# A change to a kernel

A Trainium2 kernel in Tile for eight cores. Each change is traced through the code before it is run; then its result is given, and at the end why.

## The inputs

From the reference program:

~~~python
kernel_name = 'mk_flamingo_gated_d1_seqx_r8_91030b'
~~~

The reference program's inputs, by name, type and shape, before any split over the cores:

~~~text
x: bfloat16 [16, 256, 128]
ctx_512: bfloat16 [16, 1601, 64]
g_xattn: bfloat16 [1]
g_ffn: bfloat16 [1]
L0_xattn_Wk: bfloat16 [128, 128]
L0_xattn_bk: bfloat16 [128]
L0_xattn_Wq: bfloat16 [128, 128]
L0_xattn_bq: bfloat16 [128]
L0_xattn_Wv: bfloat16 [128, 128]
L0_xattn_bv: bfloat16 [128]
L0_xattn_Wck: bfloat16 [64, 128]
L0_xattn_bck: bfloat16 [128]
L0_xattn_Wcq: bfloat16 [128, 128]
L0_xattn_bcq: bfloat16 [128]
L0_xattn_Wcv: bfloat16 [64, 128]
L0_xattn_bcv: bfloat16 [128]
L0_xattn_Wp: bfloat16 [128, 128]
L0_xattn_bp: bfloat16 [128]
L0_ffn_rw1: bfloat16 [128, 512]
L0_ffn_rb1: bfloat16 [512]
L0_ffn_rw2: bfloat16 [512, 8]
L0_ffn_rb2: bfloat16 [8]
L0_ffn_w1: bfloat16 [8, 128, 512]
L0_ffn_b1: bfloat16 [8, 512]
L0_ffn_w2: bfloat16 [8, 512, 128]
L0_ffn_b2: bfloat16 [8, 128]
~~~

## The kernel

This version passes the check below. Lines that stand in the diff are not repeated here, as marked.

~~~python
import contextlib
from collections import deque
import concourse.bass as bass
import concourse.tile as tile
from concourse import mybir
BF = mybir.dt.bfloat16
F32 = mybir.dt.float32
I32 = mybir.dt.int32
ALU = mybir.AluOpType
ACT = mybir.ActivationFunctionType
AX = mybir.AxisListType
PSUM = bass.MemoryType.PSUM
MESH = ("core_a", "core_b", "hbm")
H, D, C, T = 16, 8, 128, 256
NB = 2
UB = 12
LAG = 2
SC = 1.0 / (8.0 ** 0.5)
def input_shard_spec():
    return {"x": (MESH, None, None), "ctx_512": (MESH, None, None)}
def kernel(tc, ins, outs):
    nc = tc.nc
    out = outs[0]
    V, S, G, PE, SP = nc.vector, nc.scalar, nc.gpsimd, nc.tensor, nc.sync
    with contextlib.ExitStack() as st:
# ... lines 26 to 36 stand in the diff
            n, w = slots[bank]
            lo = (turn[bank] % n) * w
            turn[bank] += 1
            cols = 1
            for d in shape[1:]:
                cols *= d
            ap = banks[bank][0:shape[0], lo:lo + w]
            if dt != F32:
                ap = ap.bitcast(dt)
            ap = ap[:, 0:cols]
            if len(shape) == 3:
                ap = ap.rearrange("p (a b) -> p a b", b=shape[2])
            elif len(shape) == 4:
                ap = ap.rearrange("p (a b c) -> p a b c", b=shape[2], c=shape[3])
            return ap
        def bg_tile(shape, dt, name):
            return carve("bg", shape, dt)
        def acc_tile(shape, dt, name):
            return carve("acc", shape, dt)
        x_sb = cp.tile([128, 4, C], BF, name="x_sb")
        x_v = ins["x"][:].rearrange("b s c -> (b s) c").rearrange("(t p) c -> p t c", p=128)
        ctx = [cp.tile([128, 13, 64], BF, name=f"ctx{b}") for b in range(NB)]
        Wckv = cp.tile([128, 256], BF, name="Wckv")
        def load_ctx(b, eng):
            eng.dma_start(out=ctx[b][:, 0:12, :], in_=ins["ctx_512"][b, 0:1536, :].rearrange("(p k) c -> p k c", k=12))
        def load_ctx_tail(b, eng):
            eng.dma_start(out=ctx[b][0:65, 12, :], in_=ins["ctx_512"][b, 1536:1601, :])
        def load_w(nm, eng, rows=128, cols=128):
            t = cp.tile([rows, cols], BF, name="w_" + nm)
            eng.dma_start(out=t[:], in_=ins[nm][:, :])
            return t
        def load_col(nm, eng):
# ... lines 69 to 76 stand in the diff
        bck = load_col("L0_xattn_bck", SP)
        bcq = load_col("L0_xattn_bcq", SP)
        load_ctx_tail(0, SP)
        for hf in range(2):
            SP.dma_start(out=Wckv[64 * hf:64 * hf + 64, 128:256], in_=ins["L0_xattn_Wcv"][:, :])
        SP.dma_start(out=x_sb[:, 1:4, :], in_=x_v[:, 1:4, :])
        Wq = load_w("L0_xattn_Wq", SP)
        bq = load_col("L0_xattn_bq", SP)
        Wk = load_w("L0_xattn_Wk", SP)
        bk = load_col("L0_xattn_bk", SP)
        Wv = load_w("L0_xattn_Wv", SP)
        load_ctx(1, SP)
        load_ctx_tail(1, SP)
        Wp = load_w("L0_xattn_Wp", SP)
        bv = load_col("L0_xattn_bv", SP)
        bcv = load_col("L0_xattn_bcv", SP)
        g2 = cp.tile([128, 2], BF, name="g2")
        SP.dma_start(out=g2[:, 0:1], in_=ins["g_xattn"][:].unsqueeze(0).broadcast_to([128, 1]))
        SP.dma_start(out=g2[:, 1:2], in_=ins["g_ffn"][:].unsqueeze(0).broadcast_to([128, 1]))
        bp = cp.tile([1, 128], BF, name="bp")
        SP.dma_start(out=bp[:], in_=ins["L0_xattn_bp"][:].unsqueeze(0))
        rb2 = cp.tile([1, 8], BF, name="rb2")
# ... lines 99 to 128 stand in the diff
        v9s = cp.tile([128, 4, H, 9], BF, name="v9s")
        v9t = [cp.tile([128, 8, 2, 9], BF, name=f"v9t{b}") for b in range(NB)]
        v9l = [cp.tile([16, H, 9], BF, name=f"v9l{b}") for b in range(NB)]
        G.memset(v9c[0][:, :, :, 8:9], 1.0)
        for b in range(NB):
            G.memset(v9t[b][:], 0.0)
            for u in range(2):
# ... lines 136 to 149 stand in the diff
                sts = wk.tile([128, 6], F32, name=tagp + "st", tag="st")
                V.bn_stats(out=sts[:], in_=src(t))
                V.bn_aggr(out=mv[:, t, :], in_=sts[:])
            var = wk.tile([128, n], F32, name=tagp + "var", tag="var")
            V.tensor_scalar(out=var[:], in0=mv[:, :, 1], scalar1=1e-5, scalar2=None, op0=ALU.add)
            y = wk.tile([128, n], F32, name=tagp + "y", tag="y")
            V.tensor_scalar(out=y[:].bitcast(I32), in0=var[:].bitcast(I32), scalar1=1, scalar2=None, op0=ALU.logical_shift_right)
            V.tensor_scalar(out=y[:].bitcast(I32), in0=y[:].bitcast(I32), scalar1=-1, scalar2=0x5F3759DF, op0=ALU.mult, op1=ALU.add)
            tmp = wk.tile([128, n], F32, name=tagp + "tmp", tag="tmp")
            for _ in range(2):
                V.tensor_mul(out=tmp[:], in0=y[:], in1=y[:])
                V.scalar_tensor_tensor(out=tmp[:], in0=tmp[:], scalar=-0.5, in1=var[:], op0=ALU.mult, op1=ALU.mult)
                V.scalar_tensor_tensor(out=y[:], in0=tmp[:], scalar=1.5, in1=y[:], op0=ALU.add, op1=ALU.mult)
            for t in range(n):
                V.tensor_scalar(out=dst(t), in0=src(t), scalar1=mv[:, t, 0:1], scalar2=y[:, t:t + 1], op0=ALU.subtract, op1=ALU.mult)
        xn = cp.tile([128, 4, C], BF, name="xn")
        xT = cp.tile([128, 512], BF, name="xT")
        bias_f = {}
        def fcol(nm, col):
            t = cp.tile([128, 1], F32, name="f_" + nm)
            V.tensor_copy(out=t[:], in_=col[:])
            bias_f[nm] = t
        kT = cp.tile([128, 512], BF, name="kT")
        qT = cp.tile([128, 512], BF, name="qT")
# ... lines 174 to 193 stand in the diff
        Pm = [cp.tile([16, 256], BF, name=f"Pm{b}") for b in range(NB)]
        def copy(eng, out, in_):
            if eng is S:
# ... lines 197 to 245 stand in the diff
            S.activation(out=Pm[b][:], in_=p[:], func=ACT.Exp, scale=SC)
# ... lines 247 to 258 stand in the diff
            V.tensor_add(out=bs[:], in0=bv[:], in1=bcv[:])
            p = bg_tile([1, 128], F32, "pcr")
            PE.matmul(p[:], bs[:], Wp[:], start=True, stop=True)
            V.tensor_add(out=crow[:], in0=p[:], in1=bp[:])
        x2 = cp.tile([128, 4, C], F32, name="x2")
        xn2 = cp.tile([128, 4, C], BF, name="xn2")
        x2T = [cp.tile([128, 128], BF, name=f"x2T{t}") for t in range(4)]
        ysc = {}
        def normalise(t, kind, acc):
            rec = wk.tile([128, H], F32, name="rec", tag="rec")
            V.reciprocal(out=rec[:], in_=acc[:, :, 8])
            y = wk.tile([128, H, 8], F32, name="y" + kind, tag="y" + kind)
# ... lines 271 to 294 stand in the diff
            bgq.append((fn, args, label))
        def pump(n):
            for _ in range(n):
                if not bgq:
                    return
                fn, args, label = bgq.popleft()
                fn(*args)
                if label:
                    done.add(label)
# ... lines 304 to 372 stand in the diff
            sl = ([(t, "s0", 0, h) for h in range(H)] if t % 2 else []) + [(t, "sd", 0, h) for h in range(H)]
            cl = [(t, "c", j, h) for j in range(12) for h in range(H)] + [(t, "x", 0, h) for h in range(8)]
            blocks += cl + sl if t == 0 else sl + cl
        left = {}
        for t, kind, j, h in blocks:
            k = (t, "s" if kind[0] == "s" else "c")
            left[k] = left.get(k, 0) + 1
        accs = {}
# ... lines 381 to 387 stand in the diff
                accs[t, k] = acc
            return accs[t, k]
        def scores(unit):
            s = sc_tile("s")
            i = 0
            while i < len(unit):
                t, kind, j, h = unit[i]
                b = t // 2
                n = 1
                while i + n < len(unit) and (i + n) % 4 and unit[i + n] == (t, kind, j, h + n):
                    n += 1
                if kind == "c":
                    need(f"cross{t}")
                    PE.matmul(s[:, i:i + n, :], ckT[b][:, j * 128:j * 128 + 128], cqbd[t][:, h:h + n, :], start=True, stop=True)
                elif kind == "x":
                    need(f"tail{b}")
                    for u in range(2):
                        PE.matmul(s[64 * u:64 * u + 64, i:i + n, :], ckT[b][:, 1536:1600], cqbd[t][:, 8 * u + h:8 * u + h + n, :], start=True, stop=True)
                else:
                    need(f"self{t}")
                    k0 = b * T if kind == "s0" else t * 128
                    PE.matmul(s[:, i:i + n, :], kT[:, k0:k0 + 128], qbd[t][:, h:h + n, :], start=True, stop=True)
                i += n
            return s
        def mask(unit, P):
            i = 0
            while i < len(unit):
                n = 1
                if unit[i][1] == "sd":
                    while i + n < len(unit) and unit[i + n][1] == "sd":
                        n += 1
                    G.affine_select(out=P[:, i:i + n, :], in_=P[:, i:i + n, :], pattern=[[0, n], [1, 128]], compare_op=ALU.is_ge, fill=0.0, base=0, channel_multiplier=-1)
                i += n
        def pvs(unit, P):
            for i, (t, kind, j, h) in enumerate(unit):
                b = t // 2
                k = "s" if kind[0] == "s" else "c"
                acc = get_acc(t, k)
                if kind == "c":
                    PE.matmul(acc[:, h, :], P[:, i, :], v9c[b][:, j, h, :], start=False, stop=False, skip_group_check=True)
                elif kind == "x":
                    PE.matmul(acc.rearrange("p (u h) d -> p u h d", u=2)[:, :, h, :], P[:, i, :], v9t[b][:, h], start=False, stop=False, skip_group_check=True)
                else:
                    kt = 2 * b if kind == "s0" else t
                    PE.matmul(acc[:, h, :], P[:, i, :], v9s[:, kt, h, :], start=False, stop=False, skip_group_check=True)
                left[t, k] -= 1
                if left[t, k] == 0:
                    normalise(t, k, acc)
                    if left[t, "c"] == 0 and left[t, "s"] == 0:
                        need("crow")
                        if t < 3:
                            for f in reversed(chain(t)):
                                bgq.appendleft((f, (), None))
        units = [blocks[i:i + UB] for i in range(0, len(blocks), UB)]
        pend = deque()
        for ui, unit in enumerate(units):
            s = scores(unit)
            n = len(unit)
            P = pp.tile([128, UB, 128], BF, name="P", tag="P")
            S.activation(out=P[:, 0:n, :], in_=s[:, 0:n, :], func=ACT.Exp, scale=SC)
            mask(unit, P)
# ... lines 449 to 455 stand in the diff
                    pvs(*pend.popleft())
# ... lines 457 to 521 stand in the diff
            with tc.collective(replica_groups=[list(range(8))], shared_outs=[every[:]], sems=1) as cc:
                (recv,) = cc.sems
                cc.remote_dma_broadcast_einops(every[:], out_sb[:, t0:t0 + n, :].rearrange("p t c -> p (t c)"), remote_sem=recv, repeat="R p f -> S p R f")
# ... lines 525 to 535 stand in the diff
~~~

## The check

Each version is built for the chip and then run in the instruction-level simulator with its race detector on. The run must end, and the outputs must be finite and agree with the reference within bounds. A version can fail by a data race, a semaphore race, a deadlock, NaN or inf, wrong values, a read of memory that it has not written, or a refusal by the build. The simulator fills memory that was never written with NaN and refuses most reads of bytes that still belong to an earlier tile. Tile gives a tile its slot at its first write; tiles of one tag take their slots in the order in which the code first writes them, while other ready work may be reordered; a deadlock over slots is found when the kernel is built.

## Change 1, to the kernel above

~~~diff
--- before.py
+++ after.py
@@ -26,11 +26,13 @@
         cp = st.enter_context(tc.tile_pool(name="const", bufs=1))
         wk = st.enter_context(tc.tile_pool(name="work", bufs=2))
         pp = st.enter_context(tc.tile_pool(name="probs", bufs=6))
-        ps = st.enter_context(tc.tile_pool(name="ps", bufs=2, space=PSUM))
+        hp = st.enter_context(tc.tile_pool(name="hp", bufs=6))
         pa = st.enter_context(tc.tile_pool(name="pa", bufs=1, space=PSUM))
         banks = {nm: pa.tile([128, 512], F32, name=nm) for nm in ("acc", "bg")}
         turn = {"acc": 0, "bg": 0}
-        slots = {"acc": (3, 160), "bg": (2, 256)}
+        slots = {"acc": (3, 160), "bg": (1, 512)}
+        ps_stack = contextlib.ExitStack()
+        ps = ps_stack.enter_context(tc.tile_pool(name="ps", bufs=2, space=PSUM))
         def sc_tile(name):
             return ps.tile([128, UB, 128], F32, name=name, tag="sc")
         def carve(bank, shape, dt):
@@ -69,8 +71,11 @@
             t = cp.tile([128, 1], BF, name="c_" + nm)
             eng.dma_start(out=t[:], in_=ins[nm][:].unsqueeze(1))
             return t
-        S.dma_start(out=x_sb[:, 0, :], in_=x_v[:, 0, :])
+        SP.dma_start(out=x_sb[:, 0, :], in_=x_v[:, 0, :])
         load_ctx(0, SP)
+        warm = cp.tile([128, 1], F32, name="warm")
+        V.memset(warm[:], 0.0)
+        S.activation(out=warm[:], in_=warm[:], func=ACT.Exp)
         S.dma_start(out=Wckv[0:64, 0:128], in_=ins["L0_xattn_Wck"][:, :])
         S.dma_start(out=Wckv[64:128, 0:128], in_=ins["L0_xattn_Wck"][:, :])
         Wcq = load_w("L0_xattn_Wcq", SP)
@@ -99,30 +104,28 @@
         SP.dma_start(out=rb2[:], in_=ins["L0_ffn_rb2"][:].unsqueeze(0))
         b2 = cp.tile([8, 128], BF, name="b2")
         SP.dma_start(out=b2[:], in_=ins["L0_ffn_b2"][:, :])
-        brow = cp.tile([1, 9, 512], BF, name="brow")
-        SP.dma_start(out=brow[:, 0:8, :], in_=ins["L0_ffn_b1"][:, :].unsqueeze(0))
-        SP.dma_start(out=brow[:, 8, :], in_=ins["L0_ffn_rb1"][:].unsqueeze(0))
         w1raw = cp.tile([128, 9, 512], BF, name="w1raw")
+        w127 = cp.tile([128, 9, 512], BF, name="w127")
         SP.dma_start(out=w1raw[:, 8, :], in_=ins["L0_ffn_rw1"][:, :])
+        SP.dma_start(out=w127[:, 8, :], in_=ins["L0_ffn_rw1"][127:128, :].broadcast_to([128, 512]))
         SP.dma_start(out=w1raw[:, 0:8, :], in_=ins["L0_ffn_w1"][:].rearrange("e c h -> c e h"))
+        SP.dma_start(out=w127[:, 0:8, :], in_=ins["L0_ffn_w1"][:].rearrange("e c h -> c e h")[127:128].broadcast_to([128, 8, 512]))
         w2 = cp.tile([128, 8, 4, C], BF, name="w2")
-        SP.dma_start(out=w2[:], in_=ins["L0_ffn_w2"][:].rearrange("e (p k) c -> p e k c", k=4))
+        for e in range(8):
+            SP.dma_start(out=w2[:, e], in_=ins["L0_ffn_w2"][e].rearrange("(k p) c -> p k c", p=128))
         rw2 = cp.tile([128, 4, 8], BF, name="rw2")
-        SP.dma_start(out=rw2[:], in_=ins["L0_ffn_rw2"][:].rearrange("(p k) e -> p k e", k=4))
-        ident = cp.tile([128, 128], BF, name="ident")
-        G.memset(ident[:], 1.0)
-        G.affine_select(out=ident[:], in_=ident[:], pattern=[[-1, 128]], compare_op=ALU.is_equal, fill=0.0, base=0, channel_multiplier=1)
-        warm = cp.tile([128, 1], F32, name="warm")
-        V.memset(warm[:], 0.0)
-        S.activation(out=warm[:], in_=warm[:], func=ACT.Exp)
+        SP.dma_start(out=rw2[:], in_=ins["L0_ffn_rw2"][:].rearrange("(k p) e -> p k e", p=128))
         hmask = cp.tile([128, H], F32, name="hmask")
-        V.memset(hmask[:], 1.0)
+        G.memset(hmask[:], 1.0)
         G.affine_select(out=hmask[:], in_=hmask[:], pattern=[[-8, H]], compare_op=ALU.is_ge, fill=0.0, base=0, channel_multiplier=1)
         G.affine_select(out=hmask[:], in_=hmask[:], pattern=[[8, H]], compare_op=ALU.is_ge, fill=0.0, base=7, channel_multiplier=-1)
         hm = cp.tile([128, H, 128], BF, name="hm")
         V.tensor_copy(out=hm[:], in_=hmask[:].unsqueeze(2).broadcast_to([128, H, 128]))
-        zer = cp.tile([128, 144], BF, name="zer")
-        G.memset(zer[:], 0.0)
+        ident = cp.tile([128, 128], BF, name="ident")
+        V.memset(ident[:], 1.0)
+        G.affine_select(out=ident[:], in_=ident[:], pattern=[[-1, 128]], compare_op=ALU.is_equal, fill=0.0, base=0, channel_multiplier=1)
+        zer = cp.tile([128, 512], BF, name="zer")
+        V.memset(zer[:], 0.0)
         ones1 = cp.tile([1, 128], BF, name="ones1")
         G.memset(ones1[:], 1.0)
         v9c = [cp.tile([128, 12, H, 9], BF, name=f"v9c{b}") for b in range(NB)]
@@ -136,14 +139,6 @@
                 G.memset(v9t[b][64 * u:64 * u + 64, :, u, 8:9], 1.0)
         G.memset(v9s[:, :, :, 8:9], 1.0)
         G.memset(v9c[1][:, :, :, 8:9], 1.0)
-        e127 = cp.tile([1, 128], BF, name="e127")
-        G.memset(e127[:], 0.0)
-        G.memset(e127[:, 127:128], 1.0)
-        TT = cp.tile([128, 128], BF, name="TT")
-        G.memset(TT[:], 0.0)
-        G.affine_select(out=TT[:], in_=TT[:], pattern=[[0, 128]], compare_op=ALU.not_equal, fill=-1.0, base=-127, channel_multiplier=1)
-        G.tensor_add(out=TT[:], in0=TT[:], in1=ident[:])
-        G.memset(TT[:, 127:128], 0.0)
         def layer_norm(src, dst, n, tagp):
             mv = wk.tile([128, n, 2], F32, name=tagp + "mv", tag="mv")
             for t in range(n):
@@ -174,20 +169,22 @@
         cqT = cp.tile([128, 512], BF, name="cqT")
         cqbd = [cp.tile([128, H, 128], BF, name=f"cqbd{t}") for t in range(4)]
         qbd = [cp.tile([128, H, 128], BF, name=f"qbd{t}") for t in range(4)]
-        def transpose_x(t):
-            p = bg_tile([128, 128], BF, "ptx")
-            PE.transpose(out=p[:], in_=xn[:, t, :], identity=ident[:])
-            V.tensor_copy(out=xT[:, t * 128:(t + 1) * 128], in_=p[:])
+        def transpose_x(t0, n):
+            p = bg_tile([128, n * 128], BF, "ptx")
+            for t in range(t0, t0 + n):
+                PE.transpose(out=p[:, (t - t0) * 128:(t - t0 + 1) * 128], in_=xn[:, t, :], identity=ident[:])
+            V.tensor_copy(out=xT[:, t0 * 128:(t0 + n) * 128], in_=p)
         def proj(W, bias, dst, lo, n):
-            p = bg_tile([128, 256], F32, "pproj")
+            p = bg_tile([128, 512], F32, "pproj")
             PE.matmul(p[:, 0:n], W[:], xT[:, lo:lo + n], start=True, stop=True)
             V.tensor_scalar(out=dst[:, lo:lo + n], in0=p[:, 0:n], scalar1=bias_f[bias][:], scalar2=None, op0=ALU.add)
         def blockdiag(dst, src, t, h0, n):
             V.tensor_tensor(out=dst[t][:, h0:h0 + n, :], in0=src[:, t * 128:(t + 1) * 128].unsqueeze(1).broadcast_to([128, n, 128]), in1=hm[:, h0:h0 + n, :], op=ALU.mult)
-        def vproj(t):
-            p = bg_tile([128, H, 8], F32, "pv")
-            PE.matmul(p[:].rearrange("p h d -> p (h d)"), xT[:, t * 128:(t + 1) * 128], Wv[:], start=True, stop=True)
-            V.tensor_copy(out=v9s[:, t, :, 0:8], in_=p[:])
+        def vproj():
+            p = bg_tile([128, 4, 128], F32, "pv")
+            for t in range(4):
+                PE.matmul(p[:, t, :], xT[:, t * 128:(t + 1) * 128], Wv[:], start=True, stop=True)
+            V.tensor_copy(out=v9s[:, :, :, 0:8], in_=p.rearrange("p t (h d) -> p t h d", d=8))
         cT = [cp.tile([128, 7, 128], BF, name=f"cT{b}") for b in range(NB)]
         ckT = [cp.tile([128, 1601], BF, name=f"ckT{b}") for b in range(NB)]
         klbd = [cp.tile([128, H], BF, name=f"klbd{b}") for b in range(NB)]
@@ -197,49 +194,52 @@
                 S.copy(out=out, in_=in_)
             else:
                 eng.tensor_copy(out=out, in_=in_)
-        def ctx_tr(b, m0, n, pt, eng):
-            for m in range(m0, m0 + n):
-                PE.transpose(out=pt[:, m - m0, :], in_=ctx[b][:, 2 * m:2 * m + 2, :].rearrange("p k c -> p (k c)"), identity=ident[:])
-            copy(eng, cT[b][:, m0:m0 + n, :], pt[:, 0:n, :])
-        def ctx_tr_tail(b, eng):
+        def ctx_tr(b, pt, eng):
+            for m in range(6):
+                PE.transpose(out=pt[:, m, :], in_=ctx[b][:, 2 * m:2 * m + 2, :].rearrange("p k c -> p (k c)"), identity=ident[:])
+            if b:
+                PE.transpose(out=pt[0:64, 6, 0:65], in_=ctx[b][0:65, 12, :], identity=ident[0:65, 0:65])
+            copy(eng, cT[b][:, 0:6, :], pt[:, 0:6, :])
+            if b:
+                copy(eng, cT[b][0:64, 6, 0:65], pt[0:64, 6, 0:65])
+        def ctx_k(b, lo, hi, p, eng):
+            a = lo
+            while a < hi:
+                hf, m = divmod(a, 6)
+                w = min(4, hi - a, 6 - m)
+                PE.matmul(p[:, (a - lo) * 128:(a - lo + w) * 128], Wckv[64 * hf:64 * hf + 64, 0:128], cT[b][64 * hf:64 * hf + 64, m:m + w, :], start=True, stop=True)
+                a += w
+            o = ckT[b][:, lo * 128:hi * 128]
+            if eng is S:
+                S.activation(out=o, in_=p[:, 0:(hi - lo) * 128], func=ACT.Identity, bias=bias_f["bck"][:])
+            else:
+                V.tensor_scalar(out=o, in0=p[:, 0:(hi - lo) * 128], scalar1=bias_f["bck"][:], scalar2=None, op0=ALU.add)
+        def ctx_v(b, j0):
+            p = bg_tile([128, 4, 128], F32, "pcv")
+            for j in range(j0, j0 + 4):
+                hf, m = divmod(j, 6)
+                PE.matmul(p[:, j - j0, :], cT[b][64 * hf:64 * hf + 64, m, :], Wckv[64 * hf:64 * hf + 64, 128:256], start=True, stop=True)
+            V.tensor_copy(out=v9c[b][:, j0:j0 + 4, :, 0:8], in_=p.rearrange("p j (h d) -> p j h d", d=8))
+        def ctx_tr_tail(b):
             pt = bg_tile([128, 128], BF, "ptt")
             PE.transpose(out=pt[0:64, 0:65], in_=ctx[b][0:65, 12, :], identity=ident[0:65, 0:65])
-            copy(eng, cT[b][0:64, 6, 0:65], pt[0:64, 0:65])
-        def ctx_k(b, hf, m0, n, p, eng):
-            for a in range(m0, m0 + n, 4):
-                w = min(4, m0 + n - a)
-                PE.matmul(p[:, (a - m0) * 128:(a - m0 + w) * 128], Wckv[64 * hf:64 * hf + 64, 0:128], cT[b][64 * hf:64 * hf + 64, a:a + w, :], start=True, stop=True)
-            o = ckT[b][:, hf * 768 + m0 * 128: hf * 768 + (m0 + n) * 128]
-            if eng is S:
-                S.activation(out=o, in_=p[:, 0:n * 128], func=ACT.Identity, bias=bias_f["bck"][:])
-            else:
-                V.tensor_scalar(out=o, in0=p[:, 0:n * 128], scalar1=bias_f["bck"][:], scalar2=None, op0=ALU.add)
-        def ctx_k_tail(b):
-            p = bg_tile([128, 256], F32, "pkt")
+            V.tensor_copy(out=cT[b][0:64, 6, 0:65], in_=pt[0:64, 0:65])
+        def ctx_tail(b):
+            cl = wk.tile([64, 16], BF, name="cl", tag="cl")
+            V.tensor_copy(out=cl[:], in_=cT[b][0:64, 6, 64:65].broadcast_to([64, 16]))
+            p = bg_tile([128, 512], F32, "ptail")
             PE.matmul(p[:, 0:65], Wckv[0:64, 0:128], cT[b][0:64, 6, 0:65], start=True, stop=True)
+            for hf in range(2):
+                PE.matmul(p[64 * hf:64 * hf + 64, 128:256], cT[b][0:64, 6, 0:64], Wckv[0:64, 128:256], start=True, stop=True)
+            PE.matmul(p[0:16, 256:384], cl[:], Wckv[0:64, 128:256], start=True, stop=True)
             V.tensor_scalar(out=ckT[b][:, 1536:1601], in0=p[:, 0:65], scalar1=bias_f["bck"][:], scalar2=None, op0=ALU.add)
+            for u in range(2):
+                V.tensor_copy(out=v9t[b][64 * u:64 * u + 64, :, u, 0:8], in_=p[64 * u:64 * u + 64, 128 + 64 * u:192 + 64 * u].rearrange("p (h d) -> p h d", d=8))
+            V.tensor_tensor(out=v9l[b][:, :, 0:8], in0=p[0:16, 256:384].rearrange("p (h d) -> p h d", d=8), in1=ident[0:16, 0:16].unsqueeze(2).broadcast_to([16, H, 8]), op=ALU.mult)
+            V.tensor_copy(out=v9l[b][:, :, 8], in_=ident[0:16, 0:16])
             klf = wk.tile([128, 1], F32, name="klf", tag="klf")
             V.tensor_copy(out=klf[:], in_=ckT[b][:, 1600:1601])
             V.tensor_scalar(out=klbd[b][:], in0=hmask[:], scalar1=klf[:], scalar2=None, op0=ALU.mult)
-        def ctx_v(b, j0, n):
-            p = bg_tile([128, 2, H, 8], F32, "pcv")
-            for j in range(j0, j0 + n):
-                hf, m = divmod(j, 6)
-                PE.matmul(p[:, j - j0].rearrange("p h d -> p (h d)"), cT[b][64 * hf:64 * hf + 64, m, :], Wckv[64 * hf:64 * hf + 64, 128:256], start=True, stop=True)
-            V.tensor_copy(out=v9c[b][:, j0:j0 + n, :, 0:8], in_=p[:, 0:n])
-        def ctx_v_tail(b):
-            p = bg_tile([128, 2, H, 8], F32, "pcvt")
-            for hf in range(2):
-                PE.matmul(p[64 * hf:64 * hf + 64, 0].rearrange("p h d -> p (h d)"), cT[b][0:64, 6, 0:64], Wckv[0:64, 128:256], start=True, stop=True)
-            for u in range(2):
-                V.tensor_copy(out=v9t[b][64 * u:64 * u + 64, :, u, 0:8], in_=p[64 * u:64 * u + 64, 0, 8 * u:8 * u + 8, :])
-        def ctx_last(b):
-            cl = wk.tile([64, 16], BF, name="cl", tag="cl")
-            V.tensor_copy(out=cl[:], in_=cT[b][0:64, 6, 64:65].broadcast_to([64, 16]))
-            p = bg_tile([16, H, 8], F32, "pcl")
-            PE.matmul(p[:].rearrange("p h d -> p (h d)"), cl[:], Wckv[0:64, 128:256], start=True, stop=True)
-            V.tensor_tensor(out=v9l[b][:, :, 0:8], in0=p[:], in1=ident[0:16, 0:16].unsqueeze(2).broadcast_to([16, H, 8]), op=ALU.mult)
-            V.tensor_copy(out=v9l[b][:, :, 8], in_=ident[0:16, 0:16])
         def mini(b):
             p = bg_tile([16, 256], F32, "pmini")
             PE.matmul(p[:], klbd[b][:], cqT[:, b * T:(b + 1) * T], start=True, stop=True)
@@ -247,12 +247,12 @@
         tg = cp.tile([128, 2], F32, name="tg")
         def gates():
             S.activation(out=tg[:], in_=g2[:], func=ACT.Tanh)
-        w1p = cp.tile([128, 9, 4, 128], BF, name="w1p")
-        def prep_w1(e, hf):
-            p = bg_tile([128, 256], F32, "pw1")
-            PE.matmul(p[:], TT[:], w1raw[:, e, 256 * hf:256 * hf + 256], start=True, stop=False)
-            PE.matmul(p[:], e127[:], brow[:, e, 256 * hf:256 * hf + 256], start=False, stop=True)
-            V.tensor_copy(out=w1p[:, e, :, 64 * hf:64 * hf + 64], in_=p[:].rearrange("c (p k) -> c k p", k=4))
+        w1p = cp.tile([128, 9, 512], BF, name="w1p")
+        def prep_w1():
+            for e in (8, 0, 1, 2, 3, 4, 5, 6, 7):
+                G.tensor_sub(out=w1p[:, e, :], in0=w1raw[:, e, :], in1=w127[:, e, :])
+            SP.dma_start(out=w1p[127:128, 8, :], in_=ins["L0_ffn_rb1"][:].unsqueeze(0))
+            SP.dma_start(out=w1p[127:128, 0:8, :], in_=ins["L0_ffn_b1"][:, :].unsqueeze(0))
         crow = cp.tile([1, 128], BF, name="crow")
         def prep_crow():
             bs = cp.tile([128, 1], BF, name="bs")
@@ -271,24 +271,29 @@
             V.tensor_mul(out=y[:], in0=acc[:, :, 0:8], in1=rec[:].unsqueeze(2).broadcast_to([128, H, 8]))
             ysc[t, kind] = y
         def chain(t):
+            st_ = {}
             def a():
                 y = wk.tile([128, C], BF, name="yb", tag="yb")
                 V.tensor_add(out=y[:], in0=ysc[t, "c"][:].rearrange("p h d -> p (h d)"), in1=ysc[t, "s"][:].rearrange("p h d -> p (h d)"))
+                st_["y"] = y
+            def b():
                 pt = bg_tile([128, 128], BF, "pty")
-                PE.transpose(out=pt[:], in_=y[:], identity=ident[:])
+                PE.transpose(out=pt, in_=st_["y"][:], identity=ident[:])
                 yT = wk.tile([128, 128], BF, name="yT", tag="yT")
-                V.tensor_copy(out=yT[:], in_=pt[:])
+                V.tensor_copy(out=yT[:], in_=pt)
+                st_["yT"] = yT
+            def c():
                 po = bg_tile([128, 128], F32, "po")
-                PE.matmul(po[:], yT[:], Wp[:], start=True, stop=False)
-                PE.matmul(po[:], ones1[:], crow[:], start=False, stop=True)
-                V.scalar_tensor_tensor(out=x2[:, t, :], in0=po[:], scalar=tg[:, 0:1], in1=x_sb[:, t, :], op0=ALU.mult, op1=ALU.add)
-            def b():
+                PE.matmul(po, st_["yT"][:], Wp[:], start=True, stop=False)
+                PE.matmul(po, ones1[:], crow[:], start=False, stop=True)
+                V.scalar_tensor_tensor(out=x2[:, t, :], in0=po, scalar=tg[:, 0:1], in1=x_sb[:, t, :], op0=ALU.mult, op1=ALU.add)
                 layer_norm(lambda _: x2[:, t, :], lambda _: xn2[:, t, :], 1, f"ln2{t}")
                 V.memset(xn2[:, t, 127:128], 1.0)
+            def d():
                 p2 = bg_tile([128, 128], BF, "pt2")
-                PE.transpose(out=p2[:], in_=xn2[:, t, :], identity=ident[:])
-                V.tensor_copy(out=x2T[t][:], in_=p2[:])
-            return [a, b]
+                PE.transpose(out=p2, in_=xn2[:, t, :], identity=ident[:])
+                V.tensor_copy(out=x2T[t][:], in_=p2)
+            return [a, b, c, lambda: None, lambda: None, d]
         bgq = deque()
         done = set()
         def add(fn, *args, label=None):
@@ -304,69 +309,58 @@
         def need(label):
             while label not in done:
                 pump(1)
+        def keep_warm(n):
+            for _ in range(n):
+                PE.matmul(banks["acc"][:], zer[:, 0:128], zer[:], start=True, stop=True, skip_group_check=True)
         layer_norm(lambda _: x_sb[:, 0, :], lambda _: xn[:, 0, :], 1, "ln1a")
-        pt0 = ps.tile([128, 6, 128], BF, name="pt0", tag="sc")
-        ctx_tr(0, 0, 6, pt0, S)
+        ctx_tr(0, ps.tile([128, 6, 128], BF, name="pt0", tag="sc"), S)
         fcol("bck", bck)
-        ctx_k(0, 0, 0, 6, ps.tile([128, 768], F32, name="pk0", tag="sc"), S)
-        transpose_x(0)
+        ctx_k(0, 0, 6, ps.tile([128, 768], F32, name="pk0", tag="sc"), S)
+        transpose_x(0, 1)
         fcol("bcq", bcq)
         proj(Wcq, "bcq", cqT, 0, 128)
         for h0 in range(0, 16, 4):
             blockdiag(cqbd, cqT, 0, h0, 4)
-        add(ctx_v, 0, 0, 2)
-        add(lambda: ctx_k(0, 1, 0, 2, bg_tile([128, 256], F32, "pkh"), V))
-        add(ctx_v, 0, 2, 2)
-        add(lambda: ctx_k(0, 1, 2, 2, bg_tile([128, 256], F32, "pkh"), V))
-        add(ctx_v, 0, 4, 2)
-        add(lambda: ctx_k(0, 1, 4, 2, bg_tile([128, 256], F32, "pkh"), V))
-        for j in range(6, 12, 2):
-            add(ctx_v, 0, j, 2, label="ctx0" if j == 10 else None)
+        keep_warm(28)
+        def bgk():
+            return bg_tile([128, 512], F32, "pkh")
+        add(ctx_v, 0, 0)
+        add(lambda: ctx_k(0, 6, 10, bgk(), V))
+        add(ctx_v, 0, 4)
+        add(lambda: ctx_k(0, 10, 12, bgk(), V))
+        add(ctx_v, 0, 8, label="ctx0")
         add(lambda: layer_norm(lambda t: x_sb[:, 1 + t, :], lambda t: xn[:, 1 + t, :], 3, "ln1b"))
-        add(ctx_tr_tail, 0, V)
-        add(ctx_k_tail, 0)
-        add(ctx_v_tail, 0)
-        add(ctx_last, 0)
-        for t in range(1, 4):
-            add(transpose_x, t)
-        add(proj, Wcq, "bcq", cqT, 128, 128, label="cq1")
+        add(ctx_tr_tail, 0)
+        add(transpose_x, 1, 3)
+        add(ctx_tail, 0)
+        add(proj, Wcq, "bcq", cqT, 128, 384, label="cq1")
+        add(lambda: [fcol("bq", bq), fcol("bk", bk)])
         add(mini, 0, label="tail0")
-        add(lambda: [fcol("bq", bq), fcol("bk", bk)])
-        add(proj, Wk, "bk", kT, 0, 256)
-        add(proj, Wq, "bq", qT, 0, 256)
+        add(proj, Wk, "bk", kT, 0, 512)
+        add(proj, Wq, "bq", qT, 0, 512)
+        add(vproj)
         for h0 in range(0, 16, 8):
-            add(blockdiag, qbd, qT, 0, h0, 8)
-        add(vproj, 0)
-        add(vproj, 1, label="self0")
+            add(blockdiag, qbd, qT, 0, h0, 8, label="self0" if h0 else None)
         for h0 in range(0, 16, 8):
             add(blockdiag, qbd, qT, 1, h0, 8, label="self1" if h0 else None)
         for h0 in range(0, 16, 8):
             add(blockdiag, cqbd, cqT, 1, h0, 8, label="cross1" if h0 else None)
         add(gates)
         add(prep_crow, label="crow")
-        for m0, n in ((0, 3), (3, 3)):
-            add(lambda m0=m0, n=n: ctx_tr(1, m0, n, bg_tile([128, 4, 128], BF, "ptb"), V))
-        add(ctx_tr_tail, 1, V)
-        for hf in range(2):
-            for m0 in range(0, 6, 2):
-                add(lambda hf=hf, m0=m0: ctx_k(1, hf, m0, 2, bg_tile([128, 256], F32, "pkh"), V))
-                add(ctx_v, 1, hf * 6 + m0, 2)
-        add(ctx_k_tail, 1)
-        add(ctx_v_tail, 1)
-        add(ctx_last, 1, label="ctx1")
-        add(proj, Wcq, "bcq", cqT, 256, 256)
-        add(proj, Wk, "bk", kT, 256, 256)
-        add(proj, Wq, "bq", qT, 256, 256)
+        add(lambda: ctx_tr(1, bg_tile([128, 7, 128], BF, "ptb"), V))
+        add(lambda: ctx_k(1, 0, 4, bgk(), V))
+        add(ctx_v, 1, 0)
+        add(lambda: ctx_k(1, 4, 8, bgk(), V))
+        add(ctx_v, 1, 4)
+        add(lambda: ctx_k(1, 8, 12, bgk(), V))
+        add(ctx_v, 1, 8)
+        add(ctx_tail, 1)
         add(mini, 1, label="tail1")
-        add(vproj, 2)
-        add(vproj, 3)
         for t in (2, 3):
             for nm, dst, src in (("self", qbd, qT), ("cross", cqbd, cqT)):
                 for h0 in range(0, 16, 8):
                     add(blockdiag, dst, src, t, h0, 8, label=f"{nm}{t}" if h0 else None)
-        for e in (8, 0, 1, 2, 3, 4, 5, 6, 7):
-            for hf in range(2):
-                add(prep_w1, e, hf, label="w1" if (e == 7 and hf) else None)
+        add(prep_w1)
         done.add("cross0")
         blocks = []
         for t in range(4):
@@ -381,7 +375,7 @@
         def get_acc(t, k):
             if (t, k) not in accs:
                 acc = acc_tile([128, H, 9], F32, f"acc{k}{t}")
-                PE.matmul(acc[:].rearrange("p h d -> p (h d)"), zer[:, 0:128], zer[:], start=True, stop=True, skip_group_check=True)
+                PE.matmul(acc[:].rearrange("p h d -> p (h d)"), zer[:, 0:128], zer[:, 0:144], start=True, stop=True, skip_group_check=True)
                 if k == "c":
                     need(f"tail{t // 2}")
                     PE.matmul(acc[:].rearrange("p h d -> p (h d)"), Pm[t // 2][:, (t % 2) * 128:(t % 2) * 128 + 128], v9l[t // 2][:].rearrange("p h d -> p (h d)"), start=False, stop=False, skip_group_check=True)
@@ -449,7 +443,7 @@
             pend.append((unit, P))
             if ui == 2:
                 need("ctx0")
-            pump(2)
+            pump(1)
             if len(pend) > (6 if ui < 8 else LAG):
                 pvs(*pend.popleft())
                 if len(pend) > LAG:
@@ -457,65 +451,49 @@
         while pend:
             pvs(*pend.popleft())
         pump(10000)
+        ps_stack.close()
+        fh = st.enter_context(tc.tile_pool(name="fh", bufs=2, space=PSUM))
+        fo = st.enter_context(tc.tile_pool(name="fo", bufs=2, space=PSUM))
         out_sb = cp.tile([128, 4, C], BF, name="out_sb")
         oacc = cp.tile([128, 4, C], F32, name="oacc")
-        def hidden(t, es):
-            p = sc_tile("ph")
-            for i, e in enumerate(es):
+        we = cp.tile([128, 4, 8], F32, name="we")
+        def router(t0, n, hs):
+            pl = banks["acc"][:, 0:8 * n].rearrange("p (t e) -> p t e", e=8)
+            for t in range(n):
                 for k in range(4):
-                    PE.matmul(p[:, 4 * i + k, :], w1p[:, e, k, :], x2T[t][:], start=True, stop=True)
-            h = pp.tile([128, UB, 128], BF, name="hT", tag="P")
-            S.activation(out=h[:], in_=p[:], func=ACT.Silu)
-            return h
-        def router(t, h):
-            pl = acc_tile([128, 8], F32, "pl")
-            for k in range(4):
-                PE.matmul(pl[:], h[:, k, :], rw2[:, k, :], start=(k == 0), stop=False)
-            PE.matmul(pl[:], ones1[:], rb2[:], start=False, stop=True)
-            lg = wk.tile([128, 8], F32, name="lg", tag="lg")
-            V.tensor_copy(out=lg[:], in_=pl[:])
-            mx = wk.tile([128, 8], F32, name="mx", tag="mx")
-            V.max(out=mx[:], in_=lg[:])
-            dd = wk.tile([128, 1], F32, name="dd", tag="dd")
-            V.tensor_sub(out=dd[:], in0=mx[:, 0:1], in1=mx[:, 1:2])
-            th = wk.tile([128, 1], F32, name="th", tag="th")
+                    PE.matmul(pl[:, t, :], hs[t][:, k, :], rw2[:, k, :], start=(k == 0), stop=False)
+                PE.matmul(pl[:, t, :], ones1[:], rb2[:], start=False, stop=True)
+            lg = wk.tile([128, n, 8], F32, name="lg", tag="lg")
+            V.tensor_copy(out=lg[:], in_=pl)
+            mx = wk.tile([128, n, 8], F32, name="mx", tag="mx")
+            for t in range(n):
+                V.max(out=mx[:, t, :], in_=lg[:, t, :])
+            dd = wk.tile([128, n], F32, name="dd", tag="dd")
+            V.tensor_sub(out=dd[:], in0=mx[:, :, 0], in1=mx[:, :, 1])
+            th = wk.tile([128, n], F32, name="th", tag="th")
             S.activation(out=th[:], in_=dd[:], func=ACT.Tanh, scale=0.5)
-            thf = wk.tile([128, 1], F32, name="thf", tag="thf")
+            wa = wk.tile([128, n, 8], F32, name="wa", tag="wa")
+            wb = wk.tile([128, n, 8], F32, name="wb", tag="wb")
+            V.tensor_tensor(out=wa[:], in0=lg[:], in1=mx[:, :, 1:2].broadcast_to([128, n, 8]), op=ALU.is_ge)
+            V.tensor_tensor(out=wb[:], in0=lg[:], in1=mx[:, :, 0:1].broadcast_to([128, n, 8]), op=ALU.is_ge)
+            thf = wk.tile([128, n], F32, name="thf", tag="thf")
             V.tensor_scalar(out=thf[:], in0=th[:], scalar1=tg[:, 1:2], scalar2=None, op0=ALU.mult)
-            p2f = wk.tile([128, 1], F32, name="p2f", tag="p2f")
-            V.tensor_scalar(out=p2f[:], in0=th[:], scalar1=-0.5, scalar2=0.5, op0=ALU.mult, op1=ALU.add)
-            V.tensor_scalar(out=p2f[:], in0=p2f[:], scalar1=tg[:, 1:2], scalar2=None, op0=ALU.mult)
-            wa = wk.tile([128, 8], F32, name="wa", tag="wa")
-            we = wk.tile([128, 8], F32, name="we", tag="we")
-            V.tensor_scalar(out=wa[:], in0=lg[:], scalar1=mx[:, 1:2], scalar2=p2f[:], op0=ALU.is_ge, op1=ALU.mult)
-            V.tensor_scalar(out=we[:], in0=lg[:], scalar1=mx[:, 0:1], scalar2=thf[:], op0=ALU.is_ge, op1=ALU.mult)
-            V.tensor_add(out=we[:], in0=we[:], in1=wa[:])
-            web = wk.tile([128, 8], BF, name="web", tag="web")
-            V.tensor_copy(out=web[:], in_=we[:])
-            pw = acc_tile([8, 128], BF, "pw")
-            PE.transpose(out=pw[:], in_=web[:], identity=ident[:])
-            weT = wk.tile([8, 128], BF, name="weT", tag="weT")
-            V.tensor_copy(out=weT[:], in_=pw[:])
-            pq = acc_tile([128, 128], F32, "pq")
-            PE.matmul(pq[:], weT[:], b2[:], start=True, stop=True)
-            V.tensor_add(out=oacc[:, t, :], in0=pq[:], in1=x2[:, t, :])
-            return we
-        def experts(t, we, items):
-            for g in range(0, len(items), 2):
-                po = bg_tile([128, 2, 128], F32, "poe")
-                for i, (e, h, off) in enumerate(items[g:g + 2]):
-                    for k in range(4):
-                        PE.matmul(po[:, i, :], h[:, off + k, :], w2[:, e, k, :], start=(k == 0), stop=(k == 3))
-                for i, (e, h, off) in enumerate(items[g:g + 2]):
-                    dst = oacc if e < 7 else out_sb
-                    V.scalar_tensor_tensor(out=dst[:, t, :], in0=po[:, i, :], scalar=we[:, e:e + 1], in1=oacc[:, t, :], op0=ALU.mult, op1=ALU.add)
-        def ffn(t):
-            h0 = hidden(t, (8, 0, 1))
-            we = router(t, h0)
-            h1 = hidden(t, (2, 3, 4))
-            experts(t, we, [(0, h0, 4), (1, h0, 8)])
-            h2 = hidden(t, (5, 6, 7))
-            experts(t, we, [(2, h1, 0), (3, h1, 4), (4, h1, 8), (5, h2, 0), (6, h2, 4), (7, h2, 8)])
+            p2f = wk.tile([128, n], F32, name="p2f", tag="p2f")
+            V.tensor_scalar(out=p2f[:], in0=thf[:], scalar1=-0.5, scalar2=htf[:], op0=ALU.mult, op1=ALU.add)
+            V.tensor_tensor(out=wa[:], in0=wa[:], in1=p2f[:].unsqueeze(2).broadcast_to([128, n, 8]), op=ALU.mult)
+            V.tensor_tensor(out=wb[:], in0=wb[:], in1=thf[:].unsqueeze(2).broadcast_to([128, n, 8]), op=ALU.mult)
+            V.tensor_add(out=we[:, t0:t0 + n, :], in0=wa[:], in1=wb[:])
+            web = wk.tile([128, n, 8], BF, name="web", tag="web")
+            V.tensor_copy(out=web[:], in_=we[:, t0:t0 + n, :])
+            pw = banks["acc"][0:8, 0:64 * n].bitcast(BF).rearrange("p (t c) -> p t c", c=128)
+            for t in range(n):
+                PE.transpose(out=pw[:, t, :], in_=web[:, t, :], identity=ident[:])
+            weT = wk.tile([8, n, 128], BF, name="weT", tag="weT")
+            V.tensor_copy(out=weT[:], in_=pw)
+            pq = banks["acc"][:, 0:128 * n].rearrange("p (t c) -> p t c", c=128)
+            for t in range(n):
+                PE.matmul(pq[:, t, :], weT[:, t, :], b2[:], start=True, stop=True)
+            V.tensor_add(out=oacc[:, t0:t0 + n, :], in0=pq, in1=x2[:, t0:t0 + n, :])
         out_v = out[:].rearrange("b s c -> (b s) c").rearrange("(r t p) c -> p r t c", r=8, p=128)
         def gather(t0, n):
             every = cp.tile([128, 8, n * C], BF, name=f"every{t0}")
@@ -525,11 +503,47 @@
                 cc.wait_inc(recv, 16, acquire=[every[:]])
             for t in range(n):
                 SP.dma_start(out=out_v[:, :, t0 + t, :], in_=every[:, :, t * C:(t + 1) * C])
+        htf = cp.tile([128, 1], F32, name="htf")
+        V.tensor_scalar(out=htf[:], in0=tg[:, 1:2], scalar1=0.5, scalar2=None, op0=ALU.mult)
         for f in chain(3):
             f()
-        ffn(0)
-        ffn(1)
-        ffn(2)
-        gather(0, 3)
-        ffn(3)
-        gather(3, 1)
+        seq = [(0, 8), (1, 8), (2, 8)] + [(0, e) for e in range(8)] + [(1, e) for e in range(7)] + [(3, 8)]
+        seq += [(1, 7)] + [(2, e) for e in range(8)] + [(3, e) for e in range(8)]
+        hid = {}
+        outq = deque()
+        pbank = {}
+        def expert_out(t, e):
+            if e % 4 == 0:
+                pbank[t] = fo.tile([128, 4, C], F32, name="poe", tag="poe")
+            po = pbank[t][:, e % 4, :]
+            for k in range(4):
+                PE.matmul(po, hid[t, e][:, k, :], w2[:, e, k, :], start=(k == 0), stop=(k == 3))
+            if e % 2:
+                for ee in (e - 1, e):
+                    dst = oacc if ee < 7 else out_sb
+                    V.scalar_tensor_tensor(out=dst[:, t, :], in0=pbank[t][:, ee % 4, :], scalar=we[:, t, ee:ee + 1], in1=oacc[:, t, :], op0=ALU.mult, op1=ALU.add)
+            if e == 7 and t:
+                gather(*{1: (0, 2), 2: (2, 1), 3: (3, 1)}[t])
+        def retire(items):
+            for t, e in items:
+                if e < 8:
+                    expert_out(t, e)
+                elif t == 2:
+                    router(0, 3, [hid[u, 8] for u in range(3)])
+                elif t == 3:
+                    router(3, 1, [hid[3, 8]])
+        for i in range(0, len(seq), 2):
+            items = seq[i:i + 2]
+            p = fh.tile([128, 8, 128], F32, name="ph", tag="ph")
+            for a, (t, e) in enumerate(items):
+                for k in range(4):
+                    PE.matmul(p[:, 4 * a + k, :], w1p[:, e, k * 128:(k + 1) * 128], x2T[t][:], start=True, stop=True)
+            h = hp.tile([128, 8, 128], BF, name="hT", tag="hT")
+            S.activation(out=h[:], in_=p[:], func=ACT.Silu)
+            for a, (t, e) in enumerate(items):
+                hid[t, e] = h[:, 4 * a:4 * a + 4, :]
+            outq.append(items)
+            if len(outq) > 2:
+                retire(outq.popleft())
+        while outq:
+            retire(outq.popleft())
~~~

### Trace

1. Inventory, in diff order.
- Pools: `hp` (6 bufs) is added. `ps` moves onto `ps_stack`, opened after `pa`. `bg` becomes one slot of 512 columns.
- Loads: x tile 0 moves to SP and `warm` moves earlier. `brow`, `e127` and `TT` go, and `w127` comes. `w2` and `rw2` use `(k p)`. `zer` has 512 columns.
- Helpers: `transpose_x(t0, n)`, `proj` at 512, batched `vproj`, `ctx_tr`, `ctx_k(lo, hi)`, `ctx_v` over four blocks, a merged `ctx_tail`, and `prep_w1` on GpSimd plus DMA.
- `chain` splits into a, b, c, two empty entries and d. `keep_warm(28)` is added, and the queue is reordered with `pump(1)`.
- FFN: pools `fh` and `fo`, a batched router, a `seq` pipeline and three gathers.

2. PSUM space. Phase one has `acc` and `bg` at one bank each, plus `sc` at 12*128*4 = 6144 B = 3 banks, times 2: 8 banks. After `ps_stack.close()`, `fh` is 4096 B = 2 banks times 2 and `fo` is 1 bank times 2. With `pa` that is 8 again. `ps` was the last pool opened, so closing it keeps stack order. SBUF: constants come to about 120 KB, `probs` 18 KB and `hp` 12 KB, with modest work tiles. This is far from 208 KiB.

3. FFN weights. Are hidden indices consistent? `w1p[:, e, k*128:(k+1)*128]` puts hidden unit k*128+p on partition p, and `w2` and `rw2` use `"(k p)"`. They agree. The old `TT` matmul gave w[c] - w[127] for c < 127, and the `e127` matmul the bias in row 127. `G.tensor_sub` gives the difference, row 127 becoming 0, and the two DMAs into `w1p[127:128, ...]` then write `rb1` and `b1`. The subtractions and the DMAs both write row 127 of the same tile, so Tile orders them. `xn2[:, t, 127:128]` is 1.0. The algebra holds.

4. Labels. Is anything read before it is traced? `ctx0` is complete at ui 2, while scores first touch j = 6 at block 96, unit 8, and `pvs` starts at ui 6. `self0` follows `vproj` and the full `kT`. `cross2` follows every `ctx_k(1, ...)` and `ctx_v(1, ...)`, so losing `ctx1` costs nothing. `tail1` follows `ctx_tail(1)`. `cT[1][0:64, 6, 0:65]` is filled by the `if b:` branch of `ctx_tr`, and for b = 0 by `ctx_tr_tail`.

5. Accumulation bits. `ctx_tail` makes several `start=True` groups in one bank at columns 0:65, 128:256 and 256:384. Each is finished before the next, and a start clears bits, not data. `keep_warm` writes `banks["acc"]` before any accumulator opens. In `get_acc` only one accumulator is open at a time: t = 0 finishes cross before self, and the others self before cross. Nothing is lost here.

6. Row groups in the `bg` bank. `ctx_v` runs `for j in range(j0, j0 + 4): hf, m = divmod(j, 6)` and reads `cT[b][64 * hf:64 * hf + 64, m, :]`.
- j0 = 0: hf = 0 four times, so array rows 0-63 only.
- j0 = 4: j = 4, 5 give hf = 0; j = 6, 7 give hf = 1, rows 64-127.
- j0 = 8: hf = 1 four times.
For j0 = 4, j = 5 writes `p[:, 1, :]` from rows 0-63 and j = 6 writes `p[:, 2, :]` from rows 64-127. Both are 128 fp32 columns over all four quadrants of the one `bg` bank, with no read between them.

7. Does queue order close this? The Trainium skill's PSUM page says different row tiles may not access one bank at the same time, that software must synchronise them, and that two such writes of one tiling mode to one bank and quadrant raise a collision (measured at four or more fp32 columns). The TensorE page adds that loads for a non-conflicting row group overlap a running matmul and that the matmuls of distinct row groups start about 4 ns apart. Tile gives two TensorE writes queue order only and excepts precisely this case. Disjoint columns do not help, since the unit is bank and quadrant.

8. Did the earlier code have this? It called `ctx_v(b, j, 2)` with even j: pairs (4,5) and (6,7) never straddle 6. Its `ctx_k` took one `hf` per call. Between two calls stood a VectorE read of the same bank, which Tile serialises on both sides. The removed separation is therefore real. The `ones1` (K = 1) and `Pm` (K = 16) matmuls next to K = 128 ones share row group 0 with their neighbours, so they are not disjoint row tiles.

9. Other sites. `ctx_k(1, 4, 8)`: a = 4 gives hf 0, m 4, w = min(4, 4, 2) = 2. Then a = 6 gives hf 1, m 0, w = 2. Both go into one `bgk()` bank, so the same fault occurs. `ctx_v(1, 4)` repeats it. `ctx_k(0, 6, 10)`, `(0, 10, 12)`, `(1, 0, 4)` and `(1, 8, 12)` each stay in one half. `ctx_tail` reads only rows 0:64.

10. FFN pipeline. `seq` has 36 items, 18 trips. Trip 0 is (0,8),(1,8) and trip 1 is (2,8),(0,0). At trip 3, `retire` of pair 1 calls `router(0, 3, ...)` reading hT tiles 0 and 1, with four tiles allocated of six. Middle: pair 9 is (3,8),(1,7), so router 3 runs and then `gather(0, 2)`. Last: pair 17 is (3,6),(3,7), then `gather(3, 1)`. `fo` allocates at e = 0 and e = 4 in order, with at most two live. No slot cycle appears.

11. Router values. `p2f` = thf*(-0.5) + htf = tg*(0.5 - 0.5*th), as before. `pw` is 64n fp32 columns bitcast to 128n bf16, and n = 3 fits. `pq` takes 384 columns. The mask products match the old fused forms. `tensor_tensor` reads only SBUF operands here.

12. Forecast. Values, labels, space and slots hold on the printed lines. One fault stands: adjacent TensorE writes from disjoint row tiles into the `bg` bank, first at `ctx_v(0, 4)` between j = 5 and j = 6, on every schedule that keeps them adjacent. Whether the detector models row tiles is the remaining doubt. The expected failure is a PSUM bank conflict.

Verdict before the run: it fails with a data race (chance of passing: 42 in 100).

### Result

The version failed with a data race.

~~~text
concourse.bass_interp.WorkerRaceCondition: Worker process crashed during simulation: 1 (exit code 1), 2 (exit code 1), 3 (exit code 1), 4 (exit code 1), 5 (exit code 1), 6 (exit code 1), 7 (exit code 1), 8 (exit code 1)
Worker 1 raised bass_rust.PsumBankConflict: PSUM bank conflict (core 0): PE WRITE(bg_110) and the earlier PE WRITE(bg_110) both use PSUM bank 1, partitions 0-31, and nothing orders them: the earlier instruction is PE instruction #110 and engine PE is only synchronized with PE instructions through #100. PSUM collision: two Tensor Engine matmuls from different row tiles (stationary operands at SBUF partitions 0 and 64, tiling mode 64x128) write the same PSUM bank quadrant (partitions 0-127 and 0-127) without ordering. The PE array runs different row tiles of one tiling mode concurrently; on trn2 [cut]
Prior Instruction I-333 :  PE Matmult out=[dt.float32@bg_110_set+128:[[512, 128], [1, 128]]] in=[dt.bfloat16@Wckv_117_set+128:[[256, 64], [1, 128]], dt.bfloat16@cT0_221_set+640:[[896, 64], [1, 128]]] start_tensor_calc=True stop_tensor_calc=True tile_size=(64, 128) tile_position=(0, 0) ldweights=False  layer=timed_kernel
Current Instruction I-334 :  PE Matmult wait:S[DMAHW1_88]>=32 out=[dt.float32@bg_110_set+256:[[512, 128], [1, 128]]] in=[dt.bfloat16@Wckv_117_set+16512:[[256, 64], [1, 128]], dt.bfloat16@cT0_221_set+57344:[[896, 64], [1, 128]]] start_tensor_calc=True stop_tensor_calc=True tile_size=(64, 128) tile_position=(64, 0) ldweights=False  layer=timed_kernel
Prior Instruction Traceback:
File "kernel.py", line 445, in kernel
need("ctx0")
File "kernel.py", line 311, in need
pump(1)
File "kernel.py", line 306, in pump
fn(*args)
File "kernel.py", line 221, in ctx_v
PE.matmul(p[:, j - j0
~~~

## Trying a fix

Steps 6 and 9 found this. I-333 is `ctx_v(0, 4)` at j = 5, from partition 0 into `bg` offset 128; I-334 is j = 6, from partition 64 into offset 256. Each call must stay in one half. `ctx_v(1, 4)` and `ctx_k(1, 4, 8)` need the same split.

~~~diff
--- before.py
+++ after.py
@@ -215,10 +215,10 @@
             else:
                 V.tensor_scalar(out=o, in0=p[:, 0:(hi - lo) * 128], scalar1=bias_f["bck"][:], scalar2=None, op0=ALU.add)
-        def ctx_v(b, j0):
-            p = bg_tile([128, 4, 128], F32, "pcv")
-            for j in range(j0, j0 + 4):
+        def ctx_v(b, j0, n):
+            p = bg_tile([128, n, 128], F32, "pcv")
+            for j in range(j0, j0 + n):
                 hf, m = divmod(j, 6)
                 PE.matmul(p[:, j - j0, :], cT[b][64 * hf:64 * hf + 64, m, :], Wckv[64 * hf:64 * hf + 64, 128:256], start=True, stop=True)
-            V.tensor_copy(out=v9c[b][:, j0:j0 + 4, :, 0:8], in_=p.rearrange("p j (h d) -> p j h d", d=8))
+            V.tensor_copy(out=v9c[b][:, j0:j0 + n, :, 0:8], in_=p.rearrange("p j (h d) -> p j h d", d=8))
         def ctx_tr_tail(b):
             pt = bg_tile([128, 128], BF, "ptt")
@@ -325,9 +325,10 @@
         def bgk():
             return bg_tile([128, 512], F32, "pkh")
-        add(ctx_v, 0, 0)
+        add(ctx_v, 0, 0, 4)
         add(lambda: ctx_k(0, 6, 10, bgk(), V))
-        add(ctx_v, 0, 4)
+        add(ctx_v, 0, 4, 2)
         add(lambda: ctx_k(0, 10, 12, bgk(), V))
-        add(ctx_v, 0, 8, label="ctx0")
+        add(ctx_v, 0, 6, 4)
+        add(ctx_v, 0, 10, 2, label="ctx0")
         add(lambda: layer_norm(lambda t: x_sb[:, 1 + t, :], lambda t: xn[:, 1 + t, :], 3, "ln1b"))
         add(ctx_tr_tail, 0)
@@ -350,9 +351,11 @@
         add(lambda: ctx_tr(1, bg_tile([128, 7, 128], BF, "ptb"), V))
         add(lambda: ctx_k(1, 0, 4, bgk(), V))
-        add(ctx_v, 1, 0)
-        add(lambda: ctx_k(1, 4, 8, bgk(), V))
-        add(ctx_v, 1, 4)
-        add(lambda: ctx_k(1, 8, 12, bgk(), V))
-        add(ctx_v, 1, 8)
+        add(ctx_v, 1, 0, 4)
+        add(lambda: ctx_k(1, 4, 6, bgk(), V))
+        add(ctx_v, 1, 4, 2)
+        add(lambda: ctx_k(1, 6, 10, bgk(), V))
+        add(ctx_v, 1, 6, 4)
+        add(lambda: ctx_k(1, 10, 12, bgk(), V))
+        add(ctx_v, 1, 10, 2)
         add(ctx_tail, 1)
         add(mini, 1, label="tail1")
~~~

Every context call now reads one row half, and its VectorE evacuation of `bg` stands before the next call's matmuls, so the two row tiles are ordered. The ranges still cover blocks 0 to 11, and the largest tile stays at 512 columns. Three further queue entries are drained by `need` or `pump`. The remaining risk is a later fault, in the FFN pipeline or the third gather, that this early failure hid. Chance of passing: 77 in 100.

The patched version passed the check.

The patch cures the fault: every call of `ctx_k` and `ctx_v` stays in one half, with a VectorE read of `bg` between halves. The try's "its VectorE evacuation of `bg`" does not fit `ctx_k(0, 0, 6)`, which writes a `ps` tile that ScalarE reads. It gives up four-block batching in places, for three more calls. The cause's "Each call must stay in one half" is too strong: separate banks would also do. No run tested the `b = 1` splits alone, and the patched version was not run on a chip. `ctx_k` and `ctx_v` still accept a range across 6.

## Why change 1 failed

The Trainium skill's PSUM page decides the case: matmuls from different row tiles of one tiling mode must not write one bank and quadrant unordered, and disjoint columns do not help. Tile leaves two TensorE writes to queue order. Before the change, even `j` in pairs and one `hf` per `ctx_k` call kept each group in one half, and VectorE's read of the bank stood between calls.

A chip can be harmed too, when the two matmuls overlap: the page reports error 1004 for such writes at four or more fp32 columns, and these have 128.

The trace in hindsight. The forecast was right. Steps 6 and 7 decided it, and they hold: the first names the pair of matmuls, the second the rule that queue order does not cover. Step 8 names correctly what protected the starting kernel. The result settles the doubt left in step 12, whether the detector models row tiles: it does. The second site of step 9, `ctx_k(1, 4, 8)` with its 2 + 2 split, was not reached by the failing run; the patched version splits it at 6.

To carry over. When a change merges small matmuls into one PSUM bank, list the start partition of the stationary operand for each trip: if neighbours of one tiling mode contract fewer than 128 rows from different starts and write the same bank and quadrant, queue order on TensorE does not protect them.
